# A change to a kernel

A Trainium2 kernel in Tile. Each change is traced through the code before it is run; then its result is given, and at the end why.

## The inputs

From the reference program:

~~~python
kernel_name = 'mk_conv_preact_d4_conv_nchw128_3cdb8c'
~~~

The reference program's inputs, by name, type and shape:

~~~text
x: float32 [2, 128, 56, 56]
L0_conv_w_qkv: float32 [384, 128]
L0_conv_w_proj: float32 [128, 128]
L0_conv_b_proj: float32 [128]
L0_conv_ln_g: float32 [128]
L0_conv_ln_b: float32 [128]
L1_conv_weight: float32 [128, 128, 3, 3]
L1_conv_bias: float32 [128]
L2_conv_router_w: float32 [512, 8]
L2_conv_w1: float32 [8, 512, 2048]
L2_conv_w2: float32 [8, 1024, 512]
L3_conv_f_in_w: float32 [512, 128]
L3_conv_f_conv_w: float32 [256, 4]
L3_conv_f_conv_b: float32 [256]
L3_conv_f_xproj_w: float32 [40, 256]
L3_conv_f_dt_w: float32 [256, 8]
L3_conv_f_dt_b: float32 [256]
L3_conv_f_Alog: float32 [256, 16]
L3_conv_f_D: float32 [256]
L3_conv_f_out_w: float32 [128, 256]
L3_conv_b_in_w: float32 [512, 128]
L3_conv_b_conv_w: float32 [256, 4]
L3_conv_b_conv_b: float32 [256]
L3_conv_b_xproj_w: float32 [40, 256]
L3_conv_b_dt_w: float32 [256, 8]
L3_conv_b_dt_b: float32 [256]
L3_conv_b_Alog: float32 [256, 16]
L3_conv_b_D: float32 [256]
L3_conv_b_out_w: float32 [128, 256]
L3_conv_fuse_w: float32 [128, 256]
L3_conv_ln_w: float32 [128]
L3_conv_ln_b: float32 [128]
~~~

## The kernel

This version passes the check below. Parts that the changes do not touch are left out, as marked.

~~~python
from contextlib import ExitStack
import concourse.bass as bass
import concourse.tile as tile
from concourse import mybir
from concourse.masks import make_identity
from concourse._compat import with_exitstack
F32 = mybir.dt.float32
AF = mybir.ActivationFunctionType
ALU = mybir.AluOpType
AX = mybir.AxisListType
PSUM = bass.MemoryType.PSUM
EXP_LN = "natural_log_exp_and_others"
# ... lines 13 to 19 left out
T = 112
NT = BLK // T
class Net:
    def __init__(self, ctx, tc, a):
        self.tc, self.nc, self.a = tc, tc.nc, a
        nc = self.nc
        self.const = ctx.enter_context(tc.tile_pool(name="const", bufs=1))
        self.small = ctx.enter_context(tc.tile_pool(name="small", bufs=3))
# ... lines 28 to 45 left out
        self.eps = self.const.tile([P, 1], F32, name="eps")
        nc.gpsimd.memset(self.eps, 1e-5)
        self.ones = self.const.tile([1, T], F32, name="ones")
        nc.gpsimd.memset(self.ones, 1.0)
    def inverse_root(self, out, v):
        nc = self.nc
        n, m = out.shape
        ve = self.small.tile([P, NT], F32, name="ir_v", tag="ir_v")[:n, :m]
        t = self.small.tile([P, NT], F32, name="ir_t", tag="ir_t")[:n, :m]
        nc.vector.tensor_scalar_add(ve, v, 1e-5)
        nc.scalar.activation(t, ve, AF.Ln)
        nc.scalar.activation(out, t, AF.Exp, scale=-0.5)
        nc.vector.tensor_mul(t, ve, out)
        nc.vector.scalar_tensor_tensor(t, t, -0.5, out, ALU.mult, ALU.mult)
        nc.vector.scalar_tensor_tensor(out, t, 1.5, out, ALU.add, ALU.mult)
# ... lines 61 to 68 left out
    def take_stats(self, b, k):
        if k == 0:
            self.stats[b] = self.small.tile([P, NBLK, 6], F32, name=f"st{b}", tag=f"st{b}")
        self.nc.vector.bn_stats(self.stats[b][:, k, :], self.xb(b, k))
    def group_norm(self, b, pool, tag):
        nc, small = self.nc, self.small
        mv = small.tile([P, 2], F32, name="gn_mv", tag="gn_mv")
        nc.vector.bn_aggr(mv, self.stats[b].rearrange("p k s -> p (k s)"))
        ps = pool.tile([P, 512], F32, name="gn_ps", tag=tag)
        nc.tensor.matmul(ps[:, 0:1], self.group, mv[:, 0:1], start=True, stop=True)
        mean = small.tile([P, 1], F32, name="gn_mean", tag="gn_mean")
        nc.vector.tensor_copy(mean, ps[:, 0:1])
        d = small.tile([P, 1], F32, name="gn_d", tag="gn_d")
        nc.vector.tensor_sub(d, mv[:, 0:1], mean)
        q = small.tile([P, 1], F32, name="gn_q", tag="gn_q")
        nc.vector.scalar_tensor_tensor(q, d, d, mv[:, 1:2], ALU.mult, ALU.add)
        ps2 = pool.tile([P, 512], F32, name="gn_ps2", tag=tag)
        nc.tensor.matmul(ps2[:, 0:1], self.group, q, start=True, stop=True)
        rstd = small.tile([P, 1], F32, name="gn_rstd", tag="gn_rstd")
        self.inverse_root(rstd, ps2[:, 0:1])
        return mean, rstd
    def normed(self, out, in_, mean_rstd):
        self.nc.vector.tensor_scalar(out, in_, mean_rstd[0], mean_rstd[1], ALU.subtract, ALU.mult)
# ... lines 92 to 96 left out
    def layer_norm_onto(self, y, gain, bias, x, work, pool, tag):
        nc, small = self.nc, self.small
        st = small.tile([T, NT, 6], F32, name="ln_st", tag="ln_st")
        mv = small.tile([T, NT, 2], F32, name="ln_mv", tag="ln_mv")
        for t in range(NT):
            nc.vector.bn_stats(st[:, t, :], y[:, t, :])
            nc.vector.bn_aggr(mv[:, t, :], st[:, t, :])
        rstd = small.tile([T, NT], F32, name="ln_rstd", tag="ln_rstd")
        self.inverse_root(rstd, mv[:, :, 1])
        yn = work.tile([T, NT, P], F32, name="ln_yn", tag="ln_yn")
        for t in range(NT):
            nc.vector.tensor_scalar(
                yn[:, t, :], y[:, t, :], mv[:, t, 0:1], rstd[:, t : t + 1], ALU.subtract, ALU.mult
            )
        ps = pool.tile([P, 512], F32, name="ln_ps", tag=tag)
        for t in range(NT):
            nc.tensor.transpose(ps[:, t * T : (t + 1) * T], yn[:, t, :], self.ident[:T, :T])
        z = work.tile([P, BLK], F32, name="ln_z", tag="ln_z")
        nc.scalar.activation(z, ps[:, :BLK], AF.Identity, bias=bias, scale=gain)
        nc.gpsimd.tensor_add(x, x, z)
def agent_attention(net, wide=None, conv=None):
    tc, nc, a = net.tc, net.nc, net.a
    heads, hd, agents, side = 4, 32, 49, 7
    scale = hd**-0.5
    tiles = [(m, min(P, N - m)) for m in range(0, N, P)]
    with ExitStack() as ctx:
# ... lines 123 to 158 left out
        def queries(b):
            xn = image[b]
            sums = net.small.tile([P, side, side], F32, name="ag_sum", tag="ag_sum")
            nc.vector.tensor_reduce(
                sums, xn.rearrange("p (a r s q) -> p a s r q", a=side, r=8, s=side), AX.XY, ALU.add
# ... lines 164 to 186 left out
            for k in range(NBLK):
                et = work.tile([2 * agents, 2, BLK], F32, name="et", tag="et", bufs=1)
                e_ps = sc_ps.tile([P, 2, 512], F32, name="e_ps", tag="sc")
                for half in range(2):
# ... lines 191 to 198 left out
                    mx = net.small.tile([T, 2 * heads], F32, name="a_mx", tag="a_mx")
# ... lines 200 to 202 left out
                    nc.scalar.activation(e, e, AF.Exp, scale=scale)
                    sm = net.small.tile([T, 2 * heads], F32, name="a_sm", tag="a_sm")
                    nc.vector.tensor_reduce(sm, e, AX.X, ALU.add)
                    nc.vector.reciprocal(sm, sm)
                    en = work.tile(shape, F32, name="a_en", tag="a_en")
                    nc.gpsimd.tensor_tensor(en, e, sm.unsqueeze(2).to_broadcast(shape), ALU.mult)
# ... lines 209 to 218 left out
                for p in range(2):
# ... lines 220 to 223 left out
                    nc.scalar.mul(qs[b, p][:, k * BLK : (k + 1) * BLK], q_ps[:, :BLK], scale)
# ... lines 225 to 253 left out
        def maxima(b, p, k):
            q = qs[b, p]
            nmx = net.small.tile([T, NT, 2], F32, name="nmx", tag="nmx")
            for t in range(NT):
                t0 = k * BLK + t * T
                part = net.small.tile([T, 2, NBLK], F32, name="mx_part", tag="mx_part")
                for m in range(NBLK):
                    sc = sc_ps.tile([P, 2, 512], F32, name="sc_a", tag="sc")
                    for j in range(2):
                        nc.tensor.matmul(
                            sc[:T, j, :BLK],
                            q[:, t0 : t0 + T],
                            ks[b, 2 * p + j][:, m * BLK : (m + 1) * BLK],
                            start=True,
                            stop=True,
                        )
                    nc.vector.tensor_reduce(part[:, :, m], sc[:T, :, :BLK], AX.X, ALU.max)
                nc.vector.tensor_reduce(nmx[:, t, :], part, AX.X, ALU.max, negate=True)
            row = ps.tile([P, 512], F32, name="row_ps", tag="mm")
            for j in range(2):
                r = slice(64 * j + hd, 64 * j + hd + 1)
                for t in range(NT):
                    nc.tensor.matmul(
                        row[r, t * T : (t + 1) * T], nmx[:, t, j : j + 1], net.ident[:T, :T], start=True, stop=True
                    )
                nc.vector.tensor_copy(q[r, k * BLK : (k + 1) * BLK], row[r, :BLK])
        def attend(b, p, k):
            q = qs[b, p]
            cols = slice(k * BLK, (k + 1) * BLK)
            if p == 0 and k == 0:
                atts[b] = work.tile([P, N], F32, name=f"att{b}", tag="att", bufs=1)
            av = ps.tile([P, 512], F32, name="av", tag="av")
            for i, (m, size) in enumerate(tiles):
                sc = sc_ps.tile([P, 2, 512], F32, name="sc_b", tag="sc")
                for j in range(2):
                    nc.tensor.matmul(
                        sc[:size, j, :BLK], ks[b, 2 * p + j][:, m : m + size], q[:, cols], start=True, stop=True
                    )
                ex = work.tile([P, 2, BLK], F32, name="ex", tag="ex", bufs=2)
                nc.scalar.activation(ex[:size], sc[:size, :, :BLK], AF.Exp)
                for j in range(2):
                    nc.tensor.matmul(
                        av[64 * j : 64 * j + 64, :BLK],
                        va[:size, i, 2 * p + j, :],
                        ex[:size, j, :],
                        start=i == 0,
                        stop=i == len(tiles) - 1,
                    )
            for j in range(2):
                h = 2 * p + j
                rec = work.tile([P, BLK], F32, name="rec", tag="rec")
                r = slice(h * hd, (h + 1) * hd)
                nc.vector.reciprocal(rec[r, :], av[64 * j + hd : 64 * j + 2 * hd, :BLK])
                nc.vector.tensor_tensor(atts[b][r, cols], av[64 * j : 64 * j + hd, :BLK], rec[r, :], ALU.mult)
        def project(b, k):
            y = ps.tile([P, 512], F32, name="y_ps", tag="mm")
            y3 = y[:T, :].rearrange("t (n c) -> t n c", c=P)
            for t in range(NT):
                t0 = k * BLK + t * T
                nc.tensor.matmul(y3[:, t, :], net.ones, bp, start=True, stop=False)
                nc.tensor.matmul(y3[:, t, :], atts[b][:, t0 : t0 + T], wpt, start=False, stop=True)
            net.layer_norm_onto(y3, ln_g, ln_b, net.xb(b, k), work, ps, "mm")
            net.take_stats(b, k)
        blocks = [(b, p, k) for b in range(NB) for p in range(2) for k in range(NBLK)]
        for i in range(len(blocks) + 1):
            if i < len(blocks):
                b, p, k = blocks[i]
                if p == 0 and k == 0:
                    normalized(b)
                    queries(b)
                if k == 0:
                    keys(b, p)
                maxima(b, p, k)
            if i > 0:
                b, p, k = blocks[i - 1]
                if p == 0 and k == 0:
                    values(b)
                attend(b, p, k)
                if p == 1:
                    project(b, k)
    return []
def short_attention(net, wide, conv):
    tc, nc, a = net.tc, net.nc, net.a
    heads, hd, agents, side = 4, 32, 49, 7
    scale = hd**-0.5
# ... lines 339 to 345 stand in the diff
        ps = ctx.enter_context(tc.tile_pool(name="l0_ps", bufs=3, space=PSUM))
        def bank(name):
            t = ps.tile([P, 2, 512], F32, name=name, tag="sc")
            return t[:, 0, :]
        class Banks:
            def tile(self, shape, dtype, name, tag):
                return bank(name)
        banks = Banks()
        w = one.tile([P, 3, P], F32, name="w_qkv")
        nc.gpsimd.dma_start(w, a["L0_conv_w_qkv"].rearrange("(s o) c -> o s c", o=P))
        wp = one.tile([P, P], F32, name="w_proj")
        nc.gpsimd.dma_start(wp, a["L0_conv_w_proj"])
        bp = one.tile([T, P], F32, name="b_proj")
        nc.gpsimd.dma_start(bp, a["L0_conv_b_proj"].rearrange("(o c) -> o c", o=1).to_broadcast([T, P]))
        ln_g, ln_b = net.column("L0_conv_ln_g"), net.column("L0_conv_ln_b")
        wk = one.tile([P, P], F32, name="wk")
        net.transposed(wk, w[:, 1, :], banks, "mm")
        wv = one.tile([P, P], F32, name="wv")
        net.transposed(wv, w[:, 2, :], banks, "mm")
        wpt = one.tile([P, P], F32, name="wpt")
        net.transposed(wpt, wp, banks, "mm")
        full = one.tile([P, P], F32, name="full")
        nc.gpsimd.memset(full, 1.0)
        ends = one.tile([P, 2, NB, NBLK], F32, name="ends")
        asum = one.tile([T, NB, NBLK, 4 * heads], F32, name="asum")
        taps = conv.loads(one.tile([P, N], F32, name="cw", tag="k1")[:, : 9 * P], bank)
        class Image:
            pass
        images = []
        for b in range(NB):
            m = Image()
            m.b = b
            m.xn = one.tile([P, PAD * PAD], F32, name=f"xn{b}", tag=f"xn{b}")[:, :N]
            m.va = one.tile([P, len(tiles), P], F32, name=f"va{b}")
            m.sums = one.tile([P, side, side], F32, name=f"ag_sum{b}")
            m.agbd = one.tile([P, heads, agents], F32, name=f"agbd{b}")
            nc.gpsimd.memset(m.agbd, 0.0)
            m.agt = one.tile([2 * agents, 2, P], F32, name=f"agt{b}")
            m.g = one.tile([P, na], F32, name=f"g{b}")
            images.append(m)
        def stats(m, k):
            net.take_stats(m.b, k)
        def norm(m):
            m.norm = net.group_norm(m.b, banks, "mm")
        def spread(m, k):
            cols = slice(k * BLK, (k + 1) * BLK)
            if m is images[0] and k % 2 == 0:
                if k == 0:
                    m.shift = net.small.tile([P, 1], F32, name="xn_shift", tag="xn_shift")
                    nc.vector.scalar_tensor_tensor(m.shift, m.norm[0], -1.0, m.norm[1], ALU.mult, ALU.mult)
                nc.scalar.activation(m.xn[:, cols], net.xb(m.b, k), AF.Identity, bias=m.shift, scale=m.norm[1])
            else:
                net.normed(m.xn[:, cols], net.xb(m.b, k), m.norm)
            nc.vector.tensor_reduce(
                m.sums[:, k, :], m.xn[:, cols].rearrange("p (r s q) -> p s r q", r=8, s=side), AX.XY, ALU.add
            )
        def agents_of(m):
            flat = m.agbd.rearrange("p h a -> p (h a)")
            for h in range(heads):
                rows = slice(h * hd, (h + 1) * hd)
                nc.vector.tensor_scalar_mul(
                    m.agbd[rows, h, :], m.sums.rearrange("p a s -> p (a s)")[rows, :], 1.0 / 64.0
                )
        def agent_products(m):
            g_ps = ps.tile([P, 2, 512], F32, name="g_ps", tag="sc")
            flat = m.agbd.rearrange("p h a -> p (h a)")
            nc.tensor.matmul(g_ps[:, 0, :na], w[:, 0, :], flat, start=True, stop=True)
            for p in range(2):
                pair = m.agbd[:, 2 * p : 2 * p + 2, :].rearrange("p h a -> p (h a)")
                nc.tensor.transpose(g_ps[: 2 * agents, 1, p * P : (p + 1) * P], pair, net.ident)
            def fetch():
                nc.scalar.copy(m.g, g_ps[:, 0, :na])
                nc.scalar.copy(m.agt.rearrange("c p d -> c (p d)"), g_ps[: 2 * agents, 1, : 2 * P])
            return fetch
        def keys(m, k):
            if k == 0:
                m.k = one.tile([P, N], F32, name=f"k{m.b}", tag=f"k{m.b}")
            cols = slice(k * BLK, (k + 1) * BLK)
            k_ps = bank("k_ps")
            nc.tensor.matmul(k_ps[:, :BLK], wk, m.xn[:, cols], start=True, stop=True)
# ... lines 426 to 438 left out
        class Block:
            def __init__(self, m, k):
                self.m, self.k = m, k
            def q_scores(self):
                m = self.m
                s_ps = ps.tile([P, 2, 512], F32, name="s_ps", tag="sc")
                for i in range(NT):
# ... lines 446 to 452 left out
                return lambda: nc.scalar.activation(e2, s_ps[:T, :, : 2 * na], AF.Exp, scale=scale)
            def q_softmax(self):
                sm = asum[:, self.m.b, self.k, :]
                nc.vector.tensor_reduce(sm, self.e, AX.X, ALU.add)
                inv = net.small.tile([T, 4 * heads], F32, name="a_inv", tag="a_inv")
                nc.vector.reciprocal(inv, sm)
                nc.gpsimd.tensor_tensor(
                    self.e, self.e, inv.unsqueeze(2).to_broadcast([T, 4 * heads, agents]), ALU.mult
                )
            def q_turn(self):
                e_ps = ps.tile([P, 2, 512], F32, name="e_ps", tag="sc")
                for i in range(NT):
# ... lines 465 to 472 left out
                return lambda: nc.scalar.copy(self.et, e_ps[: 2 * agents, :, :BLK])
            def q_mix(self):
                q_ps = bank("q_ps")
                for p in range(2):
                    nc.tensor.matmul(q_ps[:, :BLK], self.m.agt[:, p, :], self.et[:, p, :], start=p == 0, stop=p == 1)
                self.q = work.tile([P, BLK], F32, name="q", tag="q")
                return lambda: nc.scalar.copy(self.q, q_ps[:, :BLK])
            def score(self, i):
                at, size = tiles[i]
                if i == 0:
                    self.ex, self.total, self.far = {}, None, None
                ex = work.tile([P, heads, BLK], F32, name="ex", tag="ex", bufs=5)
                self.ex[i] = ex
                for g in range(2):
                    sc = ps.tile([P, 2, 512], F32, name="sc", tag="sc")
                    for j in range(2):
                        rows = slice((2 * g + j) * hd, (2 * g + j + 1) * hd)
                        nc.tensor.matmul(
                            sc[:size, j, :BLK], self.m.k[rows, at : at + size], self.q[rows, :], start=True, stop=True
                        )
                    nc.scalar.activation(ex[:size, 2 * g : 2 * g + 2, :], sc[:size, :, :BLK], AF.Exp, scale=scale)
                if i in FAR:
                    if i == FAR[1]:
                        self.far = work.tile([P, heads, BLK], F32, name="ex_far", tag="ex_far", bufs=1)
                        nc.gpsimd.tensor_add(self.far, self.ex[FAR[0]], ex)
                    elif i != FAR[0]:
                        nc.gpsimd.tensor_add(self.far, self.far, ex)
                else:
                    near = [n for n in range(i) if n not in FAR]
                    if len(near) == 1:
                        self.total = work.tile([P, heads, BLK], F32, name="ex_sum", tag="ex_sum")
                        nc.vector.tensor_add(self.total, self.ex[near[0]], ex)
                    elif near:
                        nc.vector.tensor_add(self.total[:size], self.total[:size], ex[:size])
                if i == JOIN:
                    nc.vector.tensor_add(self.total, self.total, self.far)
            def average(self, i):
                at, size = tiles[i]
                if i == 0:
                    self.av = ps.tile([P, 512], F32, name="av", tag="av", bufs=1)
                for h in range(heads):
                    rows = slice(h * hd, (h + 1) * hd)
                    nc.tensor.matmul(
                        self.av[rows, :BLK],
                        self.m.va[:size, i, rows],
                        self.ex[i][:size, h, :],
                        start=i == 0,
                        stop=i == STEPS - 1,
                    )
                if i == STEPS - 1:
                    def fetch():
                        self.att = work.tile([P, BLK], F32, name="att", tag="att")
                        nc.scalar.copy(self.att, self.av[:, :BLK])
                    return fetch
            def sum_up(self):
                self.den = ps.tile([P, 512], F32, name="den", tag="den", bufs=1)
                for h in range(heads):
                    rows = slice(h * hd, (h + 1) * hd)
                    nc.tensor.matmul(
                        self.den[rows, :BLK], full[:, rows], self.total[:, h, :], start=True, stop=True
                    )
            def divide(self):
                rec = work.tile([P, BLK], F32, name="rec", tag="rec", bufs=1)
                nc.vector.reciprocal(rec, self.den[:, :BLK])
                nc.vector.tensor_mul(self.att, self.att, rec)
                nc.vector.tensor_reduce(ends[:, 0, self.m.b, self.k : self.k + 1], rec, AX.X, ALU.max)
                nc.vector.tensor_reduce(ends[:, 1, self.m.b, self.k : self.k + 1], rec, AX.X, ALU.min)
            def project(self):
                y_ps = bank("y_ps")
                for t in range(NT):
                    nc.tensor.matmul(
                        y_ps[:T, t * P : (t + 1) * P], self.att[:, t * T : (t + 1) * T], wpt, start=True, stop=True
                    )
                self.y = work.tile([T, NT, P], F32, name="y", tag="y")
                return lambda: nc.scalar.copy(self.y.rearrange("t n c -> t (n c)"), y_ps[:T, :])
            def measure(self):
                nc.vector.tensor_tensor(self.y, self.y, bp.unsqueeze(1).to_broadcast([T, NT, P]), ALU.add)
                st = net.small.tile([T, NT, 6], F32, name="ln_st", tag="ln_st")
                self.mv = net.small.tile([T, NT, 2], F32, name="ln_mv", tag="ln_mv")
                for t in range(NT):
# ... lines 553 to 561 stand in the diff
                        self.y[:, t, :],
                        self.mv[:, t, 0:1],
                        rstd[:, t : t + 1],
                        ALU.subtract,
                        ALU.mult,
                    )
            def turn_back(self):
                z_ps = bank("z_ps")
                for t in range(NT):
                    nc.tensor.transpose(z_ps[:, t * T : (t + 1) * T], self.y[:, t, :], net.ident[:T, :T])
                def fetch():
                    z = work.tile([P, BLK], F32, name="z", tag="z", bufs=1)
                    nc.scalar.activation(z, z_ps[:, :BLK], AF.Identity, bias=ln_b, scale=ln_g)
                    x = net.xb(self.m.b, self.k)
                    nc.gpsimd.tensor_add(x, x, z)
                return fetch
            def restat(self):
                net.take_stats(self.m.b, self.k)
        def do(stage):
            fetch = stage()
            if fetch:
                fetch()
        blocks = [Block(m, k) for m in images for k in range(NBLK)]
        def opening(m):
            todo = [lambda k=k: stats(m, k) for k in range(NBLK)]
            todo.append(lambda: norm(m))
            for k in range(NBLK):
                todo += [lambda k=k: spread(m, k), lambda k=k: keys(m, k)]
            todo += [lambda: agents_of(m), lambda: agent_products(m)]
            if m is images[0]:
                first = [getattr(blocks[0], ahead[i]) for i in sorted(ahead)]
                v = values_of(m)
                todo += [v[0], first[0], v[1], v[2], first[1], v[3], first[2], v[4], first[3]]
            else:
                todo += values_of(m)
            return todo
# ... lines 598 to 606 stand in the diff
        }
        ahead = {9: "q_scores", 11: "q_softmax", 15: "q_turn", 18: "q_mix"}
        rest = values_of(images[0])[5:] + taps + opening(images[1])
        E = mybir.EngineType
        with tc.manual_schedule(engines={E.PE, E.Activation, E.DVE}):
            nc.scalar.preload_act_table_set(EXP_LN)
            late = None
            for stage in opening(images[0]):
                fetch = stage()
                if late:
                    late()
                late = fetch
            late()
            fetches, waiting = [], []
            prev = None
            for n, blk in enumerate(blocks):
                if n == len(blocks) - 2:
                    pad = one.tile([P, PAD * PAD], F32, name="pad0", tag="xn0")
                    rest = [lambda: conv.norm(0, banks, "mm")]
                    rest += [lambda k=k: conv.pad(0, pad, k) for k in range(NBLK)]
                for i in range(STEPS):
                    for f in fetches:
                        f()
                    fetches = []
                    blk.score(i)
                    waiting.append((blk, i))
                    quota = 0 if i == 1 else 2 if i == 3 else 1
                    if n == 0 and i == 0:
                        quota = 0
                    for _ in range(quota):
                        if len(waiting) > 1:
                            who, at = waiting.pop(0)
                            fetches.append(who.average(at))
                    if i == 2 and prev:
                        prev.sum_up()
                    stage = None
                    if i in after and prev:
                        stage = getattr(prev, after[i])
                    elif i in ahead and n + 1 < len(blocks):
                        stage = getattr(blocks[n + 1], ahead[i])
                    elif rest and (i > 2 or n == 0):
                        stage = rest.pop(0)
                    if stage:
                        fetches.append(stage())
                    fetches = [f for f in fetches if f]
                prev = blk
            assert not rest
            while waiting:
                who, at = waiting.pop(0)
                fetches.append(who.average(at))
            prev.sum_up()
            for f in fetches:
                if f:
                    f()
            tail = [getattr(prev, after[i]) for i in sorted(after)]
            tail[4:4] = [None]
            for k in range(NBLK):
                if k < len(tail) and tail[k]:
                    fetch = tail[k]()
                conv.block(0, k, pad, bank("conv_ps"))
                if k < len(tail) and tail[k] and fetch:
                    fetch()
            bad = net.small.tile([P, 4], F32, name="bad", tag="bad")
            nc.vector.memset(bad, 0.0)
            worst = net.small.tile([P, 4], F32, name="worst", tag="worst")
            aflat = asum.rearrange("t b k h -> t (b k h)")
            for n, (v, op, cmp, limit) in enumerate(
                (
                    (ends[:, 0].rearrange("p b k -> p (b k)"), ALU.max, ALU.is_gt, 1e20),
                    (ends[:, 1].rearrange("p b k -> p (b k)"), ALU.min, ALU.is_lt, 1e-30),
                    (aflat, ALU.max, ALU.is_gt, 1e30),
                    (aflat, ALU.min, ALU.is_lt, 1e-20),
                )
            ):
                size = v.shape[0]
                nc.vector.tensor_reduce(worst[:size, n : n + 1], v, AX.X, op)
                nc.vector.tensor_single_scalar(bad[:size, n : n + 1], worst[:size, n : n + 1], limit, cmp)
            total = net.small.tile([P, 1], F32, name="bad_sum", tag="bad_sum")
            nc.vector.tensor_reduce(total, bad, AX.X, ALU.add)
            w_ps = bank("w_ps")
            nc.tensor.matmul(w_ps[0:1, 0:1], full[:, 0:1], total, start=True, stop=True)
            nc.vector.tensor_single_scalar(wide, w_ps[0:1, 0:1], 0.5, ALU.is_gt)
    return [0]
PAD = HW + 2
class Conv3x3:
    def __init__(self, net, keep):
        self.net = net
        self.wt = keep.tile([P, 9, P], F32, name="cwt")
        self.bias = net.column("L1_conv_bias")
        self.norms = {}
    def loads(self, raw, bank):
        net, nc = self.net, self.net.nc
        w = raw.rearrange("f (c k) -> f c k", k=9)
        nc.gpsimd.dma_start(w, net.a["L1_conv_weight"].rearrange("f c i j -> f c (i j)"))
        def turn(some):
            ps = bank("cw_ps")
            for n, k in enumerate(some):
                nc.tensor.transpose(ps[:, n * P : (n + 1) * P], w[:, :, k], net.ident)
            to = self.wt[:, some[0] : some[-1] + 1, :].rearrange("c k f -> c (k f)")
            return lambda: nc.scalar.copy(to, ps[:, : len(some) * P])
        return [lambda some=some: turn(some) for some in (range(0, 4), range(4, 8), range(8, 9))]
    def norm(self, b, ps, tag):
        self.norms[b] = self.net.group_norm(b, ps, tag)
    def pad(self, b, pad, k):
        nc = self.net.nc
        p3 = pad.rearrange("c (h w) -> c h w", w=PAD)
        r0 = 1 + k * ROWS
        edges = [p3[:, r0 : r0 + ROWS, 0], p3[:, r0 : r0 + ROWS, PAD - 1]]
        if k == 0:
            edges.append(p3[:, 0, :])
        if k == NBLK - 1:
            edges.append(p3[:, PAD - 1, :])
        for edge in edges:
            nc.gpsimd.memset(edge, 0.0)
        self.net.normed(
            p3[:, r0 : r0 + ROWS, 1 : PAD - 1],
            self.net.xb(b, k).rearrange("c (h w) -> c h w", w=HW),
            self.norms[b],
        )
    def block(self, b, k, pad, acc):
        net, nc = self.net, self.net.nc
        p3 = pad.rearrange("c (h w) -> c h w", w=PAD)
        for n in range(9):
            i, j = divmod(n, 3)
            nc.tensor.matmul(
                acc[:, :BLK].rearrange("f (r w) -> f r w", w=HW),
                self.wt[:, n, :],
                p3[:, k * ROWS + i : k * ROWS + i + ROWS, j : j + HW],
                start=n == 0,
                stop=n == 8,
            )
        nc.vector.scalar_tensor_tensor(net.xb(b, k), acc[:, :BLK], self.bias, net.xb(b, k), ALU.add, ALU.add)
        net.take_stats(b, k)
SLOTS = 128
TILES = 32
class PatchExperts:
    def __init__(self, net, keep):
        self.net, self.keep = net, keep
        self.experts, self.hidden = 8, 1024
# ... lines 746 to 752 left out
    def route(self, dram, wpool, conv):
        net, nc, a = self.net, self.net.nc, self.net.a
# ... lines 755 to 760 left out
        with tc.tile_pool(name="l2_route", bufs=1) as one, tc.tile_pool(
            name="l2_route_ps", bufs=2, space=PSUM
        ) as ps:
# ... lines 764 to 772 left out
            nc.vector.tensor_reduce(four, net.ident.rearrange("p (q e) -> p e q", q=4), AX.X, ALU.add)
# ... lines 774 to 778 left out
            before = one.tile([T, T], F32, name="before")
# ... lines 780 to 799 left out
            nc.gpsimd.tensor_scalar(floor, count_to[:, :most], float(SLOTS), 0.0, ALU.mult, ALU.add)
# ... lines 801 to 805 left out
            def patches(b):
# ... lines 807 to 842 left out
                for n in range(2):
# ... lines 844 to 846 left out
                    nc.vector.tensor_tensor(hot, hot, rank.unsqueeze(1).to_broadcast(here), ALU.mult)
                    nc.vector.tensor_reduce(lead[:, some], hot, AX.X, ALU.max)
                    nc.vector.tensor_tensor(hot, hot, wide(lead), ALU.is_equal)
                    if n == 0:
                        nc.vector.scalar_tensor_tensor(
# ... lines 852 to 855 left out
                            ALU.mult,
                            ALU.add,
# ... lines 858 to 873 left out
            nc.scalar.activation(share[1], share[1], AF.Exp)
# ... lines 875 to 887 left out
            nc.vector.tensor_tensor_scan(
# ... lines 889 to 892 left out
                ALU.mult,
                ALU.add,
# ... lines 895 to 903 left out
            nc.vector.tensor_reduce(tiles, over, AX.X, ALU.add)
            ends = one.tile([P, experts], F32, name="ends")
            nc.vector.tensor_tensor_scan(ends, every_e(net, one, experts), tiles, 0.0, ALU.mult, ALU.add)
# ... lines 907 to 917 left out
            nc.vector.tensor_reduce(whose, past, AX.X, ALU.add)
# ... lines 919 to 925 left out
            nc.vector.tensor_tensor(
# ... lines 927 to 929 left out
                ALU.add,
            )
            nc.vector.tensor_tensor(slot, slot, start[:T].unsqueeze(1).to_broadcast(shape), ALU.add)
# ... lines 933 to 938 left out
            for n, room in enumerate(rooms):
                is_slot = room[:T, : nt * SLOTS].rearrange("t (n s) -> t n s", s=SLOTS)
                what = room[:T, nt * SLOTS : nt * (SLOTS + 2 * TILES)].rearrange("t (n h j) -> t n h j", h=2, j=TILES)
                nc.vector.tensor_tensor(hots[n], hots[n], slot, ALU.mult)
                at = one.tile([T, nt], F32, name=f"at{n}")
                nc.vector.tensor_reduce(at, hots[n], AX.X, ALU.add)
# ... lines 945 to 952 left out
                nc.vector.scalar_tensor_tensor(low, tile_f, -float(SLOTS), at, ALU.mult, ALU.add)
# ... lines 954 to 960 left out
                nc.vector.tensor_tensor(
                    what[:, :, 1, :], what[:, :, 0, :], share[n].unsqueeze(2).to_broadcast(by_tile), ALU.mult
                )
                nc.vector.tensor_tensor(
                    what[:, :, 0, :], what[:, :, 0, :], token.unsqueeze(2).to_broadcast(by_tile), ALU.mult
# ... lines 966 to 996 left out
        net, nc, a = self.net, self.net.nc, self.net.a
# ... lines 998 to 1064 left out
        before = last
# ... lines 1066 to 1075 left out
    def combine(self, b, gathered, bank):
        net, nc = self.net, self.net.nc
        half = self.half
        for k in range(self.nt // NB):
# ... lines 1080 to 1092 left out
            for q in range(4):
                xv = self.place(b, q)[:, r0 : r0 + T // half, :]
                nc.vector.tensor_tensor(
                    xv, xv, tp[:, q * T : (q + 1) * T].rearrange("c (h w) -> c h w", w=half), ALU.add
# ... lines 1097 to 1104 left out
class MambaWeights:
    def __init__(self, net, one, nat, bank):
# ... lines 1107 to 1112 left out
            def tile(self, shape, dtype, name, tag):
                return bank(name)
# ... lines 1115 to 1120 left out
        for n, d in enumerate("fb"):
# ... lines 1122 to 1160 left out
            nc.scalar.activation(w.A, w.A, AF.Exp)
            nc.vector.tensor_scalar(w.A, w.A, 1e-28, -1.0, ALU.max, ALU.mult)
# ... lines 1163 to 1183 left out
def mamba_pair(net, out, wts, combine):
# ... lines 1185 to 1199 left out
    with ExitStack() as ctx:
# ... lines 1201 to 1214 left out
        def arrive(b):
            combine(b, gathered, wide_bank)
            mean, rstd = net.group_norm(b, ps, "mm")
            both_of = work.tile([P, 2], F32, name=f"norm{b}", tag=f"norm{b}", bufs=1)
            nc.vector.scalar_tensor_tensor(both_of[:, 0:1], mean, -1.0, rstd, ALU.mult, ALU.mult)
            nc.vector.tensor_copy(both_of[:, 1:2], rstd)
# ... lines 1221 to 1224 left out
        class Block:
# ... lines 1226 to 1228 left out
            def norm(self):
                self.xn = pads[(self.b * NBLK + self.k) % 2]
                scale, shift = norms[self.b]
                nc.scalar.activation(
# ... lines 1233 to 1235 left out
                    bias=shift,
                    scale=scale,
# ... lines 1238 to 1256 left out
            def measure(self):
                st = net.small.tile([T, NT, 6], F32, name="ln_st", tag="ln_st")
                self.mv = net.small.tile([T, NT, 2], F32, name="ln_mv", tag="ln_mv")
                for t in range(NT):
                    nc.vector.bn_stats(st[:, t, :], self.y[:, t, :])
                for t in range(NT):
                    nc.vector.bn_aggr(self.mv[:, t, :], st[:, t, :])
            def root(self):
                t = net.small.tile([T, NT], F32, name="ln_t", tag="ln_t")
                self.rstd = net.small.tile([T, NT], F32, name="ln_rstd", tag="ln_rstd")
                nc.scalar.activation(t, self.mv[:, :, 1], AF.Ln, bias=net.eps[:T])
                nc.scalar.activation(self.rstd, t, AF.Exp, scale=-0.5)
            def newton(self):
                t = net.small.tile([T, NT], F32, name="ln_t", tag="ln_t")
                v = net.small.tile([T, NT], F32, name="ln_v", tag="ln_v")
                self.shift = net.small.tile([T, NT], F32, name="ln_shift", tag="ln_shift")
                nc.gpsimd.tensor_scalar(v, self.mv[:, :, 1], -0.5, -0.5e-5, ALU.mult, ALU.add)
                nc.gpsimd.tensor_mul(t, v, self.rstd)
                nc.gpsimd.tensor_mul(t, t, self.rstd)
                nc.gpsimd.tensor_scalar(t, t, 1.0, 1.5, ALU.mult, ALU.add)
                nc.gpsimd.tensor_mul(self.rstd, self.rstd, t)
                nc.gpsimd.tensor_mul(t, self.mv[:, :, 0], self.rstd)
                nc.gpsimd.tensor_scalar(self.shift, t, -1.0, 0.0, ALU.mult, ALU.add)
            def normalize(self):
                for t in range(NT):
                    nc.scalar.activation(
# ... lines 1283 to 1285 left out
                        bias=self.shift[:, t : t + 1],
                        scale=self.rstd[:, t : t + 1],
                    )
            def turn_back(self):
                z_ps = mm("z_ps")
                for t in range(NT):
                    nc.tensor.transpose(z_ps[:, t * T : (t + 1) * T], self.y[:, t, :], net.ident[:T, :T])
                def fetch():
                    z = self.room[:, :BLK]
                    nc.scalar.activation(z, z_ps[:, :BLK], AF.Identity, bias=ln_b, scale=ln_w)
# ... lines 1296 to 1300 left out
        class Half:
# ... lines 1302 to 1304 left out
            def conv(self, m):
# ... lines 1306 to 1318 left out
                return lambda: nc.scalar.activation(
                    self.xc[:, m, :], pm[:, :BLK], AF.Identity, bias=w.conv_b[:, m : m + 1]
# ... lines 1321 to 1352 left out
            def step(self, m):
# ... lines 1354 to 1358 left out
                bias = self.w.dt_b[:, m : m + 1]
                def fetch():
                    nc.scalar.activation(self.e[:, m, :], pm[:, :BLK], AF.Abs, bias=bias)
                    nc.scalar.activation(self.dt[:, m, :], pm[:, :BLK], AF.Relu, bias=bias)
                return fetch
            def exps(self):
                self.u = work.tile([P, 2, BLK], F32, name="sp_u", tag="sp_u", bufs=1)
                nc.scalar.activation(self.e, self.e, AF.Exp, scale=-1.0)
                nc.scalar.activation(self.u, self.e, AF.Identity, bias=1.0)
            def error(self):
                nc.vector.scalar_tensor_tensor(self.e, self.u, 1.0, self.e, ALU.subtract, ALU.subtract)
            def log(self):
                nc.scalar.activation(self.u, self.u, AF.Ln)
# ... lines 1372 to 1392 left out
            def decay(self, u):
                j, m = self.unit(u)
                self.dA[u] = ps.tile([P, 1024], F32, name="dA", tag="dA", bufs=2)
                for r in range(2):
                    nc.scalar.activation(
                        self.dA[u][:, r * BLK : (r + 1) * BLK],
                        self.dt2[:, m, r, :],
                        AF.Exp,
                        scale=self.w.A[:, j, 2 * m + r : 2 * m + r + 1],
                    )
            def push(self, u):
# ... lines 1404 to 1406 left out
                nc.gpsimd.tensor_tensor(
                    self.dBu[u], self.dtu2[:, m], self.B[:, j, :].unsqueeze(1).to_broadcast(shape), ALU.mult
# ... lines 1409 to 1415 left out
            def scan(self, u):
# ... lines 1417 to 1424 left out
                nc.vector.tensor_tensor_scan(hf, af, bf, 0.0, ALU.mult, ALU.add)
                if m == 1:
                    shape = [P, 4, BLK]
                    h4 = h.rearrange("p m r t -> p (m r) t")
                    if self.by_pool(u):
                        c = self.C[:, self.w.pooled.index(j), :].unsqueeze(1).to_broadcast(shape)
                        nc.gpsimd.tensor_tensor(h4, h4, c, ALU.mult)
                    else:
                        c = self.c_ps[:, :BLK].unsqueeze(1).to_broadcast(shape)
                        nc.vector.tensor_tensor(h4, h4, c, ALU.mult)
# ... lines 1435 to 1462 left out
        for n, blk in enumerate(blocks):
# ... lines 1464 to 1519 left out
            book(at + 8, blk.measure)
            book(at + 9, blk.root)
# ... lines 1522 to 1577 left out
def layers(tc, a, out, wide, attention):
    with ExitStack() as ctx:
        net = Net(ctx, tc, a)
        keep = ctx.enter_context(tc.tile_pool(name="keep2", bufs=1, side="right"))
        with tc.tile_pool(name="l1_keep", bufs=1) as taps:
# ... lines 1583 to 1587 left out
            with tc.tile_pool(name="l2_w", bufs=2) as wpool:
                with tc.tile_pool(name="l1_ps", bufs=2, space=PSUM) as ps, tc.tile_pool(name="l1", bufs=2) as nat:
# ... lines 1590 to 1607 left out
                with tc.tile_pool(name="l2_work", bufs=2, reuse_waits="tile") as work, tc.tile_pool(
# ... lines 1609 to 1639 left out
~~~

## The check

Each version is built for the chip and then run in the instruction-level simulator with its race detector on. The run must end, and the outputs must be finite and agree with the reference within bounds. A version can fail by a data race, a semaphore race, a deadlock, NaN or inf, wrong values, a read of memory that it has not written, or a refusal by the build. The simulator fills memory that was never written with NaN and refuses most reads of bytes that still belong to an earlier tile. Tile gives a tile its slot at its first write; tiles of one tag take their slots in the order in which the code first writes them, while other ready work may be reordered; a deadlock over slots is found when the kernel is built.

## Change 1, to the kernel above

~~~diff
--- before.py
+++ after.py
@@ -339,7 +339,7 @@
     na = heads * agents
     tiles = [(m, min(P, N - m)) for m in range(0, N, P)]
     STEPS = len(tiles)
-    FAR, JOIN = (0, 1, 3, 5, 7, 9, 13, 15), 19
+    FAR, JOIN = (0, 1, 3, 5, 7, 9, 11, 13), 20
     with ExitStack() as ctx:
         one = ctx.enter_context(tc.tile_pool(name="l0_one", bufs=1))
         work = ctx.enter_context(tc.tile_pool(name="l0_work", bufs=2))
@@ -553,9 +553,17 @@
                     nc.vector.bn_stats(st[:, t, :], self.y[:, t, :])
                 for t in range(NT):
                     nc.vector.bn_aggr(self.mv[:, t, :], st[:, t, :])
+            def root(self):
+                t = net.small.tile([T, NT], F32, name="ln_t", tag="ln_t")
+                self.rstd = net.small.tile([T, NT], F32, name="ln_rstd", tag="ln_rstd")
+                nc.scalar.activation(t, self.mv[:, :, 1], AF.Ln, bias=net.eps[:T])
+                nc.scalar.activation(self.rstd, t, AF.Exp, scale=-0.5)
             def normalize(self):
-                rstd = net.small.tile([T, NT], F32, name="ln_rstd", tag="ln_rstd")
-                net.inverse_root(rstd, self.mv[:, :, 1])
+                rstd = self.rstd
+                t = net.small.tile([T, NT], F32, name="ln_t", tag="ln_t")
+                nc.vector.scalar_tensor_tensor(t, self.mv[:, :, 1], 1e-5, rstd, ALU.add, ALU.mult)
+                nc.vector.scalar_tensor_tensor(t, t, -0.5, rstd, ALU.mult, ALU.mult)
+                nc.vector.scalar_tensor_tensor(rstd, t, 1.5, rstd, ALU.add, ALU.mult)
                 for t in range(NT):
                     nc.vector.tensor_scalar(
                         self.y[:, t, :],
@@ -598,9 +606,10 @@
         def values_of(m):
             return [lambda i=i: values(m, i) for i in range(0, len(tiles), 4)]
         after = {
-            4: "divide",
+            3: "divide",
             7: "project",
-            10: "measure",
+            8: "measure",
+            10: "root",
             12: "normalize",
             14: "turn_back",
             17: "restat",
~~~

### Trace

1. The diff in order.
 - FAR becomes (0,1,3,5,7,9,11,13) and JOIN 20. This touches `ex` (5 slots), `ex_far` (1 slot), `ex_sum`.
 - New `root`: tags `ln_t`, `ln_rstd` (small, 3 slots), reads `self.mv`, `net.eps`.
 - `normalize` drops `inverse_root` and does three DVE steps on a new `ln_t` and on `self.rstd`.
 - `after` goes from 6 keys {4,7,10,12,14,17} to 7 keys {3,7,8,10,12,14,17}. It drives the main loop, `rest` consumption and `tail`.

2. Sizes. The view `"p (r s q)"` with r=8, s=7 and side 7 gives 56-wide images, so N=3136. One BLK is 8 rows of 56, which is 448. NBLK=7, T=112, NT=4. The tiles number 25 (24 full, the last of 64 rows), so STEPS=25. `m.sums[:, k, :]` with side 7 agrees with NBLK=7. There are 14 blocks.

3. Does the new FAR/JOIN still sum every ex once? At i=0 nothing is added. At i=1, `self.far = ex0+ex1`. i=2 has near=[] and adds nothing. i=3 adds to far. At i=4, near=[2] and `total = ex2+ex4`. 5, 7, 9, 11 and 13 go to far, while 6, 8, 10, 12 and 14..24 go to total. At i=20 total takes ex20 and then far, whose last add was at i=13. At i=24 only `[:64]` is added. All 25 enter once, and FAR has no size-64 tile. Ex2 is read at i=4, before slot reuse at i=7. The next block's `ex_far`, first written at its i=1, waits for the DVE read at i=20, which is earlier in DVE order, so no cycle forms.

4. Is divide at 3 early? With the quotas, one entry remains waiting from i=3 of block 0 on. In block 1 at i=0 the list is (0,24),(1,0), and it pops (0,24), whose fetch writes `att` at the start of i=1. `if i == 2 and prev: prev.sum_up()` writes `den` at i=2. Divide at i=3 reads `den` and `att`, both written earlier in code. Later blocks: at i=1 the quota is 0, at i=3 it is 2, and the backlog returns to one. This holds for all blocks.

5. Project at 7, measure at 8. Project's fetch (`nc.scalar.copy` into `self.y`) is emitted at the top of i=8, before `score(8)` and before measure's DVE reads. The read finds its writer, and Tile supplies the wait. Keys 3, 7, 8, 10, 12, 14 and 17 do not meet ahead's 9, 11, 15 and 18.

6. Root operands. `self.mv` [112,4,2] is written by `bn_aggr` at i=8. `nc.scalar.activation(t, self.mv[:, :, 1], AF.Ln, bias=net.eps[:T])` reads eps, memset to 1e-5 in `Net.__init__`. Ln and Exp share the set `natural_log_exp_and_others`, as the Trainium skill's ScalarE page states. `self.rstd` is written at i=10 and read at i=12. All operands are SBUF.

7. Arithmetic in normalize: t=(v+1e-5)·r, then t·(-0.5)·r, then (t+1.5)·r. That is the same Newton step as `inverse_root`. `ln_t` is requested once by root and once by normalize per block. With 3 slots, each `t` dies at its own last use, so no old holder blocks. The ACT→DVE dependency is ordinary. Nothing is wrong here.

8. Does `assert not rest` still hold? First filling: values 2 + taps 3 + opening(images[1]) 7+1+14+2+7=31, which makes 36. Block 0 offers 25-4=21. Block 1 offers i=3..24, 22 slots, less 7 after keys and 4 ahead keys, which is 11. The total is 32, and the other 4 go in block 2, long before block 6 runs `q_scores` of block 7. At n=12, 8 entries face 11 slots. The assertion holds.

9. The tail: `tail = [getattr(prev, after[i]) for i in sorted(after)]` and then `tail[4:4] = [None]`. Before the change there were 6 stages, and the insert made 7: divide, project, measure, normalize, None, turn_back, restat. Now 7 stages become 8: 0 divide, 1 project, 2 measure, 3 root, 4 None, 5 normalize, 6 turn_back, 7 restat.

10. Does the loop reach index 7? `for k in range(NBLK)` runs k=0..6. First trip, k=0: `divide`. Middle trip, k=3: `root`. Last trip, k=6: `turn_back`, then conv.block(0,6), then its fetch adds z to x. Index 7, `restat`, is never called, and nothing after the loop touches `tail`. The build has no assertion on its length.

11. What is lost? `restat` of block 13 is `net.take_stats(1, 6)`. Its neighbours in the main loop did run: block 7 (k=0) allocated a fresh `stats[1]` [P,7,6] under tag `st1`, and blocks 7..12 wrote indices 0..5 at the following block's i=17. Index 6 of that tile has no writer. The earlier `stats[1]`, filled by `opening(images[1])`, was another slot of the 3.

12. Who reads it? `group_norm` does `bn_aggr(mv, self.stats[b].rearrange("p k s -> p (k s)"))` over all 42 columns. In this function `conv.norm(0, ...)` reads only image 0, whose block 6 had its restat at n=7, i=17. The call for image 1 lies in left-out lines of `layers`. Conv3x3's `pad(b,...)` reads `self.norms[b]`, so image 1 needs `conv.norm(1, ...)`, unless another take_stats(1,6) comes first. `conv.block(1,6)` makes one only after that norm.

13. What would the bytes be? If this is the second `st1` tile, its slot (of three) had no earlier tile, so six columns hold the fill. The first read of them is `bn_aggr`, ahead of any output. NaN would then pass through the group matmul to the whole image.

14. Forecast. Score sums, divide timing, Newton step and `rest` counts all close. The dropped `restat` is certain on every schedule, as it is a count of 8 against 7 trips. It is met first as a read of statistics that were never written, with NaN as its consequence.

Verdict before the run: it reads memory that it has not written, or goes out of bounds (chance of passing: 4 in 100).

### Result

The version read memory that it had not written, or went out of bounds.

~~~text
RuntimeError: Attempt to read data for sbuf tensor st1_4129 (id: 405) accessed memory that's partially uninitialized
~~~

## Trying a fix

Steps 9 to 11 found it: the refused `st1_4129` (id 405) carries tag `st1`, image 1's statistics, partly uninitialized because column 6 lacks its `restat`. Seven keys plus `tail[4:4] = [None]` exceed seven trips. Dropping the pause restores the fit and keeps `root`.

~~~diff
--- before.py
+++ after.py
@@ -669,5 +669,4 @@
                     f()
             tail = [getattr(prev, after[i]) for i in sorted(after)]
-            tail[4:4] = [None]
             for k in range(NBLK):
                 if k < len(tail) and tail[k]:
~~~

Seven stages now meet seven trips: `root` at k=3, `normalize` at 4, `turn_back` at 5 with its fetch after that trip's convolution, and `restat` at 6, after the addition to x. Every column of `st1` gets a writer. The lost pause only lets the transposes follow `normalize` by one trip, and Tile supplies that wait. No tile or slot is added; the remaining risk is a fault later in the program that the stop concealed. Chance of passing: 93 in 100.

The patched version passed the check.

The run confirms that seven stages drained in seven trips give image 1's statistics their last column; the patched version was not run on a chip. The patch cures the fault, since `restat` now computes the missing column. It gives up the empty trip and keeps all of the change. In change 1 that trip stood between `root` and `normalize`, as step 9 lists, and `turn_back` already followed `normalize` by one trip. Against change 1, then, the removed line brings `normalize` one trip closer to `root`; only in the kernel before the change did the pause stand ahead of the transposes. The pass shows no second fault behind the first.

## Why change 1 failed

The deciding rule comes from the code: a list drained by a loop of fixed length, with no assertion on what is left, loses, without any error, whatever lies past the last trip, padding included. Before the change the stages and the pad filled the trips exactly, with nothing to spare. A chip would be harmed (not run): by the code, mean and variance would take in six stale values per partition, whatever the slot held.

The trace in hindsight. The forecast was right, and by the true cause. Steps 9 and 10 decided it by the count, and step 11 found what the lost stage should have written. Steps 12 and 13 rested in part on left-out lines of `layers` for the norm of image 1; the message settles that the partly written tile is read, but not by which line. It also shows the check stopping at the read, so the NaN spread in step 13 was not reached. The patched version keeps this FAR/JOIN, `after` and Newton code, so its pass agrees with steps 3 to 8 in the simulator.

To carry over. When a stage is added to a table that a fixed-length loop drains, recount the list, padding entries included, against the trips, and find what the dropped last stage should have written.
